# A change to a kernel

A Trainium2 kernel in raw Bass. Each change is traced through the code before it is run; then its result is given, and at the end why.

## The inputs

From the reference program:

~~~python
kernel_name = 'mk_xattn_ffn_d1_seqx_r8_4ef74f'
~~~

The reference program's inputs, by name, type and shape:

~~~text
x: float32 [32, 128, 128]
ctx_1024: float32 [32, 128, 128]
mask_BxS2_bf1: bool [32, 128]
L0_xattn_Wq: float32 [128, 128]
L0_xattn_Wkv: float32 [256, 128]
L0_xattn_Wc: float32 [128, 128]
L0_ffn_router_w: float32 [8, 128]
L0_ffn_w1: float32 [8, 512, 128]
L0_ffn_b1: float32 [8, 512]
L0_ffn_w2: float32 [8, 128, 512]
L0_ffn_b2: float32 [8, 128]
~~~

## The kernel

This version passes the check below. Parts that the changes do not touch are left out, as marked.

~~~python
from contextlib import ExitStack
import concourse.bass as bass
from concourse import mybir
F32 = mybir.dt.float32
BF16 = mybir.dt.bfloat16
U8 = mybir.dt.uint8
ALU = mybir.AluOpType
ACT = mybir.ActivationFunctionType
AX = mybir.AxisListType
P = 128
BATCH, SEQ, D = 32, 128, 128
HEADS = 16
HD = D // HEADS
PAIRS = HEADS // 2
GB = 4
GROUPS = BATCH // GB
GT = GB * SEQ
GH = GB * HEADS
EPS = 1e-5
EXPERTS, FF = 8, 512
FC = FF // P
HALF = P // 2
SLOT = 2 * HD
SIDE_ROW = 6 * SLOT
SHIFT_ROW = SIDE_ROW + 3
ROWS = SIDE_ROW + 6
Q_PARTS = (0, 0, 1, 1, 0, 2)
K_PARTS = (0, 1, 0, 1, 2, 0)
UNITS = HEADS // 4
# ... lines 30 to 36 stand in the diff
    for _ in range(3):
        bits = np.array(rest, np.float32).view(np.uint32)
        top = np.array((int(bits) & 0xFFFF0000), np.uint32).view(np.float32)
        parts.append(float(top))
        rest = np.float32(rest - top)
    return parts
def xattn_ffn(nc, x, ctx_t, mask, mask_t, wq_t, wkv_t, wc_t, router_t, w1_t, b1_t, w2_t, b2, out):
    stack = ExitStack()
    with stack:
        def sb(name, shape, dt=F32):
            return stack.enter_context(nc.sbuf_tensor(name, shape, dt))
        def ps(name, shape, dt=F32):
            return stack.enter_context(nc.psum_tensor(name, shape, dt))
        def sem(name):
            return stack.enter_context(nc.semaphore(name))
# ... lines 52 to 59 stand in the diff
        wkv_sb = sb("wkv_sb", [P, 2 * D])
# ... lines 61 to 68 stand in the diff
        var_eps = sb("var_eps", [P, GB])
        minus_half = sb("minus_half", [P, GB])
        zero = sb("zero", [P, 1])
        rstd = sb("rstd", [P, GB])
        qscale = sb("qscale", [P, GB])
        xq = sb("xq", [P, GB, D])
        xq_t = sb("xq_t", [P, GT])
        q32 = sb("q32", [P, GT])
        k32 = sb("k32", [P, GT])
        qpart = [sb(f"qpart{i}", [P, GT], BF16) for i in range(3)]
# ... lines 79 to 93 stand in the diff
        w1_sb = sb("w1_sb", [P, EXPERTS, FF])
        w2_sb = sb("w2_sb", [P, EXPERTS, FC, D])
        b1_sb = sb("b1_sb", [P, EXPERTS, FC])
        b2_sb = sb("b2_sb", [EXPERTS, D])
        iota_i = sb("iota_i", [P, EXPERTS], mybir.dt.int32)
        iota8 = sb("iota8", [P, EXPERTS])
        logits = sb("logits", [P, GB, EXPERTS])
        chosen = [sb(f"chosen{i}", [P, GB, EXPERTS]) for i in range(2)]
        tmp8 = sb("tmp8", [P, GB, EXPERTS])
        masked = sb("masked", [P, GB, EXPERTS])
        top = [sb(f"top{i}", [P, GB]) for i in range(2)]
        index = sb("index", [P, GB])
        gap = sb("gap", [P, GB])
        ratio = sb("ratio", [P, GB])
# ... lines 108 to 120 stand in the diff
        x_loaded = sem("x_loaded")
# ... lines 122 to 130 stand in the diff
        values_set = sem("values_set")
        mask_prep = sem("mask_prep")
        ln_stats = sem("ln_stats")
        ln_moments = sem("ln_moments")
        ln_var = sem("ln_var")
        ln_rstd = sem("ln_rstd")
        ln_scale = sem("ln_scale")
        xq_ready = sem("xq_ready")
        xqt_done = sem("xqt_done")
        xqt_copied = sem("xqt_copied")
        q_done = sem("q_done")
        q_copied = sem("q_copied")
        k_done = sem("k_done")
        k_masked = sem("k_masked")
        v_done = sem("v_done")
        v_copied = sem("v_copied")
        q_split = sem("q_split")
        k_split = sem("k_split")
        smax_done = sem("smax_done")
        max_taken = sem("max_taken")
        shift_split = sem("shift_split")
        shift_turned = sem("shift_turned")
        shift_copied = sem("shift_copied")
# ... lines 154 to 159 stand in the diff
        yt_copied = sem("yt_copied")
        proj_done = sem("proj_done")
        resid_done = sem("resid_done")
        out_stored = sem("out_stored")
        router_steps = sem("router_steps")
        ratio_done = sem("ratio_done")
        logits_done = sem("logits_done")
        gate_done = sem("gate_done")
        gate_copied = sem("gate_copied")
        bias_done = sem("bias_done")
        hidden_done = sem("hidden_done")
        gelu_done = sem("gelu_done")
        expert_done = sem("expert_done")
        expert_added = sem("expert_added")
        ffn_loaded = sem("ffn_loaded")
# ... lines 175 to 181 stand in the diff
        @block.sync
        def _(sp):
            sp.dma_start(mask_rows8[:], mask).then_inc(masks_loaded, 16)
            sp.dma_start(mask_cols8[:], mask_t).then_inc(masks_loaded, 16)
            sp.dma_start(xs[:, 0:GB, :], x[:, 0:GB, :]).then_inc(x_loaded, 16)
            sp.dma_start(xs[:, GB:, :], x[:, GB:, :]).then_inc(x_loaded, 16)
            sp.dma_start(wq_sb[:], wq_t).then_inc(weights_loaded, 16)
            sp.dma_start(wkv_sb[:], wkv_t).then_inc(weights_loaded, 16)
            sp.dma_start(wc_sb[:], wc_t).then_inc(weights_loaded, 16)
# ... lines 191 to 246 stand in the diff
        @block.gpsimd
        def _(pool):
            nc.gpsimd.memset(ident[:], 0.0).then_inc(ident_zero, 1)
            nc.gpsimd.memset(ident_b[:], 0.0).then_inc(ident_zero, 1)
            pool.wait_ge(ident_zero, 2)
            for m in (ident, ident_b):
                nc.gpsimd.affine_select(out=m[:], in_=m[:], compare_op=ALU.not_equal, fill=1.0, base=0,
                                        pattern=[[-1, P]], channel_multiplier=1).then_inc(ident_made, 1)
            nc.gpsimd.iota(iota_i[:], [[1, EXPERTS]], base=EXPERTS, channel_multiplier=0).then_inc(ident_made, 1)
# ... lines 256 to 262 stand in the diff
                pool.wait_ge(src_ready, g + 1)
                nc.gpsimd.tensor_tensor(parts[0][:], src[:], no_shift, ALU.add).then_inc(step, 1)
                pool.wait_ge(step, 4 * g + 1)
                nc.gpsimd.tensor_tensor(rest[:], src[:], parts[0][:], ALU.subtract).then_inc(step, 1)
                pool.wait_ge(step, 4 * g + 2)
# ... lines 268 to 285 stand in the diff
        @block.scalar
        def _(act):
            def copy_xqt(g, first=False):
                act.wait_ge(xqt_done, g + 1)
                if not first:
                    act.wait_ge(q_done, g)
                nc.scalar.activation(xq_t[:], prep[:], ACT.Copy).then_inc(xqt_copied, 1)
            def copy_q(g, first=False):
                act.wait_ge(q_done, g + 1)
                if not first:
                    act.wait_ge(q_split, 4 * g)
                nc.scalar.activation(q32[:], prep[:], ACT.Copy).then_inc(q_copied, 1)
# ... lines 298 to 313 stand in the diff
                    act.wait_ge(attn_done, n - 1 + CREDIT)
                w = HEADS * SEQ // 2
                nc.scalar.activation(probs[np_][:, u * w:(u + 1) * w],
                                     sexp[u][:].rearrange("p i h q -> p (i h q)"), ACT.Exp).then_inc(exp_done, 1)
            def copy_yt(n, first):
                act.wait_ge(yt_done, n + 1 + CREDIT)
# ... lines 320 to 355 stand in the diff
                copy_xqt(g + GROUPS, True)
                act.wait_ge(router_steps, ROUTER_STEPS * g + 10)
                nc.scalar.activation(ratio[:], gap[:], ACT.Exp).then_inc(ratio_done, 1)
                act.wait_ge(gate_done, g + 1)
                nc.scalar.activation(gate_t[:], prep[0:EXPERTS, :], ACT.Copy).then_inc(gate_copied, 1)
                for e in range(EXPERTS):
                    for c in range(FC):
                        m = FC * e + c
                        act.wait_ge(hidden_done, EXPERTS * FC * g + m + 1)
                        if e >= 2:
                            act.wait_ge(expert_done, EXPERTS * g + e - 1)
                        nc.scalar.activation(hidden[e % 2][:, c, :], hidden_ps[m % 4], ACT.Gelu,
                                             bias=b1_sb[:, e, c:c + 1]).then_inc(gelu_done, 1)
        @block.tensor
        def _(pe):
            def turn_xq(g):
                pe.wait_ge(xq_ready, GB * (g + 1))
                for b in range(GB):
                    last = nc.tensor.transpose(prep[:, b * SEQ:(b + 1) * SEQ], xq[:, b, :], ident[:])
                last.then_inc(xqt_done, 1)
            def project_q(g):
# ... lines 377 to 393 stand in the diff
                    pe.wait_ge(max_taken, 4 * UNITS * g + j - 1)
                ks = slice(b * SEQ, (b + 1) * SEQ)
                for i in range(2):
                    for hp in range(2):
                        last = nc.tensor.matmul(smax[j % 2][:, i, hp, :], qstack[gp][0:ROWS, 2 * u + i, hp, ks],
                                                kstack[gp][0:ROWS, 2 * u + i, ks], start=True, stop=True)
                last.then_inc(smax_done, 1)
            def scores_for_exp(n, b, gp, u, free):
                if free:
                    pe.wait_ge(exp_done, 2 * n + u - 1)
                ks = slice(b * SEQ, (b + 1) * SEQ)
                for i in range(4):
                    last = nc.tensor.matmul(sexp[u][:, i, :, :], kstack[gp][0:ROWS, 4 * u + i, ks],
                                            qstack[gp][0:ROWS, 4 * u + i, :, ks], start=True, stop=True)
                last.then_inc(sexp_done, 1)
            def attend(n, b, gp, first):
                pe.wait_ge(exp_done, 2 * n + 2)
# ... lines 411 to 426 stand in the diff
            for g in range(2):
                if g:
                    pe.wait_ge(q_copied, g)
                project_k(g, g)
                pe.wait_ge(k_masked, g + 1)
                turn_xq(g)
                project_q(g)
            pe.wait_ge(q_copied, 2)
            project_v(0, 0)
            stacks_ready(pe, 0, 0)
# ... lines 437 to 489 stand in the diff
            with pe.Fori(0, GROUPS) as g:
                turn_xq(g + GROUPS)
                pe.wait_ge(xqt_copied, g + GROUPS + 1)
                for b in range(GB):
                    last = nc.tensor.matmul(tail[:, b * EXPERTS:(b + 1) * EXPERTS], xq_t[:, b * SEQ:(b + 1) * SEQ],
                                            router_sb[:], start=True, stop=True)
                last.then_inc(logits_done, 1)
                def up(e):
                    for c in range(FC):
                        m = FC * e + c
                        if m >= 4:
                            pe.wait_ge(gelu_done, EXPERTS * FC * g + m - 3)
                        nc.tensor.matmul(hidden_ps[m % 4], w1_sb[:, e, c * P:(c + 1) * P], xq_t[:],
                                         start=True, stop=True).then_inc(hidden_done, 1)
                def down(e):
                    pe.wait_ge(gelu_done, EXPERTS * FC * g + FC * (e + 1))
                    if e >= 2:
                        pe.wait_ge(expert_added, (EXPERTS + 1) * GB * g + GB * e)
                    for b in range(GB):
                        for c in range(FC):
                            last = nc.tensor.matmul(expert_ps[e % 2][:, b, :], hidden[e % 2][:, c, b * SEQ:(b + 1) * SEQ],
                                                    w2_sb[:, e, c, :], start=(c == 0), stop=(c == FC - 1))
                    last.then_inc(expert_done, 1)
                up(0)
                pe.wait_ge(router_steps, ROUTER_STEPS * (g + 1) + 1)
                for b in range(GB):
                    last = nc.tensor.transpose(prep[0:EXPERTS, b * SEQ:(b + 1) * SEQ], gate[:, b, :], ident[:])
                last.then_inc(gate_done, 1)
                pe.wait_ge(gate_copied, g + 1)
                for b in range(GB):
                    last = nc.tensor.matmul(tail[:, b * D:(b + 1) * D], gate_t[:, b * SEQ:(b + 1) * SEQ], b2_sb[:],
                                            start=True, stop=True)
                last.then_inc(bias_done, 1)
# ... lines 523 to 526 left out
        @block.vector
        def _(dve):
            steps = [0]
            def step(ins):
                steps[0] += 1
                ins.then_inc(mask_prep, 1)
            dve.sem_inc(resid_done, CREDIT)
            dve.wait_ge(masks_loaded, 32)
            step(nc.vector.tensor_copy(mask_rows[:], mask_rows8[:]))
            step(nc.vector.tensor_scalar(mask_cols[:], mask_cols8[:], float(HD) ** -0.5, None, ALU.mult))
# ... lines 537 to 543 stand in the diff
                step(nc.vector.tensor_copy(query_terms[:, s, :], mask_rows[:]))
            def layernorm_stats(g, done=0):
                for b in range(GB):
                    nc.vector.bn_stats(stats[:, b, :], xs[:, GB * g + b, :]).then_inc(ln_stats, 1)
                dve.wait_ge(ln_stats, GB * (g + done + 1))
                mean_sum, mean_diff, moment_sum, diff_sq = (ln_tmp[:, i, :] for i in range(4))
                nc.vector.tensor_tensor(mean_sum, stats[:, :, 1], stats[:, :, 4], ALU.add).then_inc(ln_moments, 1)
                nc.vector.tensor_tensor(mean_diff, stats[:, :, 1], stats[:, :, 4], ALU.subtract).then_inc(ln_moments, 1)
                nc.vector.tensor_tensor(moment_sum, stats[:, :, 2], stats[:, :, 5], ALU.add).then_inc(ln_moments, 1)
                dve.wait_ge(ln_moments, 6 * (g + done) + 3)
# ... lines 554 to 559 left out
            def layernorm_apply(g, first=False, done=0):
                dve.wait_ge(ln_rstd, g + done + 1)
                if done:
                    nc.vector.tensor_copy(qscale[:], rstd[:]).then_inc(ln_scale, 1)
                else:
                    nc.vector.tensor_tensor(qscale[:], rstd[:], mask_cols[:, bass.ds(GB * g, GB)], ALU.mult).then_inc(ln_scale, 1)
                dve.wait_ge(ln_scale, g + done + 1)
                if not first:
                    dve.wait_ge(xqt_done, g + done)
                for b in range(GB):
                    nc.vector.tensor_scalar(xq[:, b, :], xs[:, GB * g + b, :], mean[:, b:b + 1], qscale[:, b:b + 1],
# ... lines 571 to 604 stand in the diff
                dve.wait_ge(proj_done, n + 1 + CREDIT)
                nc.vector.tensor_tensor(xs[:, n, :], xs[:, n, :], tail[:, 0:D], ALU.add).then_inc(resid_done, 1)
            dve.wait_ge(x_loaded, 32)
            for g in range(2):
# ... lines 609 to 636 stand in the diff
            nc.vector.tensor_copy(iota8[:], iota_i[:]).then_inc(router_steps, 1)
            with dve.Fori(0, GROUPS) as g:
                dve.wait_ge(resid_done, BATCH + CREDIT)
                layernorm_stats(g, GROUPS)
                layernorm_apply(g, False, GROUPS)
                count = [0]
                def did(ins, wait=True):
                    count[0] += 1
                    ins.then_inc(router_steps, 1)
                    if wait:
# ... lines 647 to 651 left out
                did(nc.vector.tensor_copy(logits[:], tail[:, 0:GB * EXPERTS].rearrange("p (b e) -> p b e", b=GB)))
                for k, src in enumerate((logits, masked)):
                    did(nc.vector.tensor_reduce(top[k][:], src[:], AX.X, ALU.max))
                    if k:
                        did(nc.vector.tensor_tensor(gap[:], top[1][:], top[0][:], ALU.subtract))
                    did(nc.vector.tensor_tensor(tmp8[:], src[:], wide(top[k]), ALU.is_equal))
# ... lines 658 to 667 left out
                did(nc.vector.reciprocal(share[0][:], index[:]))
# ... lines 669 to 674 left out
                for b in range(GB):
                    nc.vector.tensor_tensor(xs[:, GB * g + b, :], xs[:, GB * g + b, :], tail[:, b * D:(b + 1) * D],
# ... lines 677 to 684 left out
def kernel(x, ctx_1024, mask_BxS2_bf1, L0_xattn_Wq, L0_xattn_Wkv, L0_xattn_Wc, L0_ffn_router_w, L0_ffn_w1, L0_ffn_b1,
# ... lines 686 to 692 left out
    def pair_columns(w_t):
        return w_t.reshape(D, PAIRS, 2, HD).transpose(0, 2, 3, 1).reshape(D, D)
    x, ctx = np.asarray(x), np.asarray(ctx_1024)
    mask = np.asarray(mask_BxS2_bf1).view(np.uint8)
    wkv_t = np.asarray(L0_xattn_Wkv).T
    arrays = {
        "x": lay(x.transpose(1, 0, 2)),
        "ctx_t": lay(ctx.transpose(2, 0, 1).reshape(D, BATCH * SEQ)),
        "mask": lay(mask.reshape(GROUPS, GT)),
# ... lines 702 to 707 left out
        "b1_t": lay(np.asarray(L0_ffn_b1).reshape(EXPERTS, FC, P).transpose(2, 0, 1)),
        "w2_t": lay(np.asarray(L0_ffn_w2).reshape(EXPERTS, D, FC, P).transpose(3, 0, 2, 1)),
# ... lines 710 to 714 left out
    out = nc.dram_tensor("out_dram", (SEQ, BATCH, D), mb.dt.float32, kind="ExternalOutput").ap()
# ... lines 716 to 718 left out
~~~

## The check

Each version is built for the chip and then run in the instruction-level simulator with its race detector on. The run must end, and the outputs must be finite and agree with the reference within bounds. A version can fail by a data race, a semaphore race, a deadlock, NaN or inf, wrong values, a read of memory that it has not written, or a refusal by the build. The simulator fills memory that was never written with NaN and refuses most reads of bytes that still belong to an earlier tile.

## Change 1, to the kernel above

~~~diff
--- before.py
+++ after.py
@@ -30,7 +30,9 @@
 UW = 4 * SEQ
 ROUTER_STEPS = 19
 CREDIT = 1
-S1_SPREAD = (6, 5, 5, 0)
+RING = 3
+LOOPED = 6
+HEADROOM = 32
 def bf16_parts(value):
     import numpy as np
     rest, parts = np.float32(value), []
@@ -52,8 +54,6 @@
         xs = sb("xs", [P, BATCH, D])
         mask_rows8 = sb("mask_rows8", [GROUPS, GT], U8)
         mask_rows = sb("mask_rows", [GROUPS, GT], BF16)
-        key_terms = sb("key_terms", [GROUPS, 6, GT], BF16)
-        query_terms = sb("query_terms", [GROUPS, 6, GT], BF16)
         mask_cols8 = sb("mask_cols8", [P, BATCH], U8)
         mask_cols = sb("mask_cols", [P, BATCH])
         wq_sb = sb("wq_sb", [P, D])
@@ -61,8 +61,8 @@
         wc_sb = sb("wc_sb", [P, D])
         ident = sb("ident", [P, P])
         ident_b = sb("ident_b", [P, P], BF16)
-        ctx_sb = [sb(f"ctx{i}", [P, GT]) for i in range(2)]
-        kmask = [sb(f"kmask{i}", [P, GT], BF16) for i in range(2)]
+        ctx_sb = [sb(f"ctx{i}", [P, GT]) for i in range(RING)]
+        kmask = [sb(f"kmask{i}", [P, GT], BF16) for i in range(RING)]
         stats = sb("stats", [P, GB, 6])
         mean = sb("mean", [P, GB])
         ln_tmp = sb("ln_tmp", [P, 4, GB])
@@ -79,15 +79,17 @@
         kpart = [sb(f"kpart{i}", [P, GT], BF16) for i in range(3)]
         qrest = sb("qrest", [P, GT])
         krest = sb("krest", [P, GT])
-        qstack = [sb(f"qstack{i}", [P, PAIRS, 2, GT], BF16) for i in range(2)]
-        kstack = [sb(f"kstack{i}", [P, PAIRS, GT], BF16) for i in range(2)]
-        negmax = sb("negmax", [P, PAIRS, 2, GB])
-        shift = sb("shift", [P, 3, GH], BF16)
-        shift_rest = sb("shift_rest", [P, GH])
-        shift_t = sb("shift_t", [P, 2, SEQ], BF16)
+        qstack = [sb(f"qstack{i}", [P, PAIRS, 2, GT], BF16) for i in range(RING)]
+        kstack = [sb(f"kstack{i}", [P, PAIRS, GT], BF16) for i in range(RING)]
+        negmax = sb("negmax", [P, PAIRS, 2])
+        shift = [sb(f"shift{i}", [P, 3, HEADS], BF16) for i in range(2)]
+        shift_rest = sb("shift_rest", [P, HEADS])
+        shift_t = [sb(f"shift_t{i}", [3 * HEADS, SEQ], BF16) for i in range(2)]
         probs = [sb(f"probs{i}", [P, HEADS * SEQ]) for i in range(2)]
-        values = [sb(f"values{i}", [P, GB, HEADS, HD + 1]) for i in range(2)]
+        key_terms, query_terms = (t[0:GROUPS, 0:3 * GT].bitcast(BF16).rearrange("g (s t) -> g s t", s=6) for t in probs)
+        values = [sb(f"values{i}", [P, GB, HEADS, HEADROOM]) for i in range(RING)]
         denom = sb("denom", [P, HEADS])
+        attn_t = sb("attn_t", [P, HEADS // 4, SEQ])
         y = sb("y", [P, HEADS, HD])
         y_t = sb("y_t", [P, SEQ])
         router_sb = sb("router_sb", [P, EXPERTS])
@@ -108,13 +110,14 @@
         share = [sb(f"share{i}", [P, GB]) for i in range(2)]
         gate = sb("gate", [P, GB, EXPERTS])
         gate_t = sb("gate_t", [EXPERTS, GT])
-        hidden = [sb(f"hidden{i}", [P, FC, GT]) for i in range(2)]
+        hidden = [probs[i][:].rearrange("p (c t) -> p c t", c=FC) for i in range(2)]
         smax = [ps(f"smax{i}", [P, 2, 2, SEQ]) for i in range(2)]
         sexp = [ps(f"sexp{i}", [P, 4, 2, SEQ]) for i in range(2)]
         prep = ps("prep", [P, GT])
         tail = ps("tail", [P, GT])
         shift_ps = prep[:].bitcast(BF16)
-        attn_ps = tail[:, 0:HEADS * (HD + 1)].rearrange("p (h c) -> p h c", c=HD + 1)
+        attn_ps = tail[:].rearrange("p (h q) -> p h q", q=SEQ)
+        heads_ps = tail[:].rearrange("p (h c) -> p h c", c=HEADROOM)
         key_terms_d = nc.dram_tensor("key_terms_d", [GROUPS, 6, GT], BF16, kind="Internal").ap()
         query_terms_d = nc.dram_tensor("query_terms_d", [GROUPS, 6, GT], BF16, kind="Internal").ap()
         mask_d = nc.dram_tensor("mask_d", [GROUPS, GT], BF16, kind="Internal").ap()
@@ -122,9 +125,9 @@
         weights_loaded = sem("weights_loaded")
         masks_loaded = sem("masks_loaded")
         terms_stored = sem("terms_stored")
-        ctx_loaded = [sem(f"ctx_loaded{i}") for i in range(2)]
-        stacks_loaded = [sem(f"stacks_loaded{i}") for i in range(2)]
-        shift_loaded = sem("shift_loaded")
+        ctx_loaded = [sem(f"ctx_loaded{i}") for i in range(RING)]
+        stacks_loaded = [sem(f"stacks_loaded{i}") for i in range(RING)]
+        shift_loaded = [sem(f"shift_loaded{i}") for i in range(2)]
         ident_zero = sem("ident_zero")
         ident_made = sem("ident_made")
         cleared = sem("cleared")
@@ -154,6 +157,8 @@
         sexp_done = sem("sexp_done")
         exp_done = sem("exp_done")
         attn_done = sem("attn_done")
+        attn_copied = sem("attn_copied")
+        heads_done = sem("heads_done")
         denom_done = sem("denom_done")
         y_ready = sem("y_ready")
         yt_done = sem("yt_done")
@@ -175,7 +180,9 @@
         STACK_DMAS = len(K_PARTS) + 2 * len(Q_PARTS) + 2
         neg = bf16_parts(-1e9)
         def stacks_ready(eng, g, gp):
-            eng.wait_ge(stacks_loaded[gp], 16 * STACK_DMAS * ((g - gp) // 2 + 1))
+            eng.wait_ge(stacks_loaded[gp], 16 * STACK_DMAS * ((g - gp) // RING + 1))
+        def ctx_ready(eng, g, gp):
+            eng.wait_ge(ctx_loaded[gp], 32 * ((g - gp) // RING + 1))
         hidden_ps = [sexp[i][:].rearrange("p i h q -> p (i h q)")[:, k * GT:(k + 1) * GT] for i in range(2) for k in range(2)]
         expert_ps = [smax[i][:].rearrange("p i h q -> p (i h) q") for i in range(2)]
         block = stack.enter_context(nc.Block())
@@ -191,56 +198,67 @@
             for dst, src in ((router_sb, router_t), (w1_sb, w1_t), (w2_sb, w2_t), (b1_sb, b1_t), (b2_sb, b2)):
                 sp.dma_start(dst[:], src).then_inc(ffn_loaded, 16)
             sp.wait_ge(mask_prep, 10)
-            sp.dma_start(key_terms_d, key_terms[:]).then_inc(terms_stored, 16)
-            sp.dma_start(query_terms_d, query_terms[:]).then_inc(terms_stored, 16)
+            sp.dma_start(key_terms_d, key_terms).then_inc(terms_stored, 16)
+            sp.dma_start(query_terms_d, query_terms).then_inc(terms_stored, 16)
             sp.dma_start(mask_d, mask_rows[:]).then_inc(terms_stored, 16)
             sp.wait_ge(terms_stored, 48)
             def load_ctx(g, gp):
                 sp.dma_start(ctx_sb[gp][:], ctx_t[:, bass.ds(g * GT, GT)]).then_inc(ctx_loaded[gp], 16)
                 sp.dma_start(kmask[gp][:], mask_d[bass.ds(g, 1), :].to_broadcast([P, GT])).then_inc(ctx_loaded[gp], 16)
-            def stack_keys(gp):
-                for slot, part in enumerate(K_PARTS):
-                    rows = kstack[gp][SLOT * slot:SLOT * (slot + 1)]
-                    sp.dma_start(rows, kpart[part][:]).then_inc(stacks_loaded[gp], 16)
-            def stack_queries(gp):
-                for slot, part in enumerate(Q_PARTS):
-                    for hp in range(2):
-                        row = SLOT * slot + HD * hp
-                        sp.dma_start(qstack[gp][row:row + HD, :, hp, :],
-                                     qpart[part][HALF * hp:HALF * (hp + 1), :]).then_inc(stacks_loaded[gp], 16)
-            def load_stacks(g, gp, reuse):
-                if reuse:
-                    sp.wait_ge(sexp_done, 8 * (g - 1))
+            def stack_part(gp, part, step, g):
+                sp.wait_ge(k_split if step == "k" else q_split, 4 * g + (1, 3, 4)[part])
+                for slot in range(len(K_PARTS)):
+                    if step == "k" and K_PARTS[slot] == part:
+                        sp.dma_start(kstack[gp][SLOT * slot:SLOT * (slot + 1)], kpart[part][:]).then_inc(stacks_loaded[gp], 16)
+                    if step == "q" and Q_PARTS[slot] == part:
+                        for hp in range(2):
+                            row = SLOT * slot + HD * hp
+                            sp.dma_start(qstack[gp][row:row + HD, :, hp, :],
+                                         qpart[part][HALF * hp:HALF * (hp + 1), :]).then_inc(stacks_loaded[gp], 16)
+            def load_terms(g, gp):
                 for tile, terms, copies in ((kstack[gp], key_terms_d, PAIRS), (qstack[gp], query_terms_d, HEADS)):
                     src = terms[bass.ds(g, 1), :, :].rearrange("g s t -> (g s) t").rearrange("s (o t) -> s o t", o=1)
                     sp.dma_start(tile[SIDE_ROW:ROWS], src.to_broadcast([6, copies, GT])).then_inc(stacks_loaded[gp], 16)
-                sp.wait_ge(k_split, 4 * (g + 1))
-                stack_keys(gp)
-                sp.wait_ge(q_split, 4 * (g + 1))
-                stack_queries(gp)
-            def load_shift(g, gp):
-                sp.wait_ge(shift_copied, 2 * (g + 1))
-                rows = qstack[gp][SHIFT_ROW:ROWS].rearrange("s i h t -> s (i h t)")
-                sp.dma_start(rows[0:2, :], shift_t[:, 0, :]).then_inc(shift_loaded, 16)
-                sp.dma_start(rows[2:3, :], shift_t[0:GH, 1, :]).then_inc(shift_loaded, 16)
+            def load_shift(n, g, gp, b):
+                sp.wait_ge(shift_copied, n + 1)
+                rows = qstack[gp][SHIFT_ROW:ROWS].rearrange("s i h t -> s (i h) t")
+                sp.dma_start(rows[:, :, b * SEQ:(b + 1) * SEQ], shift_t[b % 2][:]).then_inc(shift_loaded[b % 2], 16)
             load_ctx(0, 0)
             load_ctx(1, 1)
-            sp.wait_ge(cleared, 2)
-            load_stacks(0, 0, False)
-            load_stacks(1, 1, False)
-            load_shift(0, 0)
+            sp.wait_ge(cleared, RING)
+            for g in range(2):
+                load_terms(g, g)
+                for side in "kq":
+                    for part in range(3):
+                        stack_part(g, part, side, g)
+            for b in range(GB - 1):
+                load_shift(b, 0, 0, b)
             def group(g, gp, next_group, second_next):
+                ahead, two_ahead = (gp + 1) % RING, (gp + 2) % RING
                 if second_next:
-                    sp.wait_ge(v_copied, g + 1)
-                    load_ctx(g + 2, gp)
+                    load_ctx(g + 2, two_ahead)
+                    sp.wait_ge(sexp_done, 8 * g + 2)
+                    load_terms(g + 2, two_ahead)
+                load_shift(GB * g + 3, g, gp, 3)
                 if second_next:
-                    load_stacks(g + 2, gp, True)
+                    for part in range(3):
+                        stack_part(two_ahead, part, "k", g + 2)
                 if next_group:
-                    load_shift(g + 1, 1 - gp)
-            with sp.Fori(0, GROUPS // 2 - 1) as it:
-                for gp in range(2):
-                    group(2 * it + gp, gp, True, True)
+                    load_shift(GB * g + 4, g + 1, ahead, 0)
+                if second_next:
+                    stack_part(two_ahead, 0, "q", g + 2)
+                if next_group:
+                    load_shift(GB * g + 5, g + 1, ahead, 1)
+                if second_next:
+                    for part in (1, 2):
+                        stack_part(two_ahead, part, "q", g + 2)
+                if next_group:
+                    load_shift(GB * g + 6, g + 1, ahead, 2)
+            with sp.Fori(0, LOOPED // RING) as it:
+                for gp in range(RING):
+                    group(RING * it + gp, gp, True, True)
             group(GROUPS - 2, 0, True, False)
+            group(GROUPS - 1, 1, False, False)
             sp.wait_ge(expert_added, GROUPS * (EXPERTS + 1) * GB)
             sp.dma_start(out, xs[:]).then_inc(out_stored, 16)
             sp.wait_ge(out_stored, 16)
@@ -256,7 +274,7 @@
             nc.gpsimd.memset(minus_half[:], -0.5).then_inc(ident_made, 1)
             nc.gpsimd.memset(zero[:], 0.0).then_inc(ident_made, 1)
             pool.wait_ge(ident_made, 5)
-            for i in range(2):
+            for i in range(RING):
                 nc.gpsimd.memset(values[i][:], 1.0).then_inc(values_set, 1)
             no_shift = zero[:].to_broadcast([P, GT])
             def split(g, src, parts, rest, src_ready, step):
@@ -268,18 +286,18 @@
                 nc.gpsimd.tensor_tensor(parts[1][:], rest[:], no_shift, ALU.add).then_inc(step, 1)
                 pool.wait_ge(step, 4 * g + 3)
                 nc.gpsimd.tensor_tensor(parts[2][:], rest[:], parts[1][:], ALU.subtract).then_inc(step, 1)
-            def splits(g, reuse):
+            def splits(g, gp, reuse):
                 pool.wait_ge(ln_var, g + 1)
                 nc.gpsimd.tensor_tensor(rstd[:], var_eps[:], minus_half[:], ALU.pow).then_inc(ln_rstd, 1)
                 if reuse:
-                    stacks_ready(pool, g - 1, reuse - 1)
+                    stacks_ready(pool, g - 1, (gp - 1) % RING)
                 split(g, k32, kpart, krest, k_masked, k_split)
                 split(g, q32, qpart, qrest, q_copied, q_split)
-            splits(0, 0)
-            splits(1, 1)
-            with pool.Fori(0, GROUPS // 2 - 1) as it:
-                for gp in range(2):
-                    splits(2 * it + gp + 2, 2 - gp)
+            splits(0, 0, False)
+            splits(1, 1, True)
+            with pool.Fori(0, LOOPED // RING) as it:
+                for gp in range(RING):
+                    splits(RING * it + gp + 2, (gp + 2) % RING, True)
             with pool.Fori(0, GROUPS) as g:
                 pool.wait_ge(ln_var, GROUPS + g + 1)
                 nc.gpsimd.tensor_tensor(rstd[:], var_eps[:], minus_half[:], ALU.pow).then_inc(ln_rstd, 1)
@@ -298,16 +316,19 @@
             def copy_v(g, gp, first=False):
                 act.wait_ge(v_done, g + 1)
                 if not first:
-                    act.wait_ge(attn_done, 4 * (g - 1) + CREDIT)
+                    act.wait_ge(attn_done, 4 * (g - 1))
                 nc.scalar.activation(values[gp][:, :, :, 0:HD],
                                      prep[:].rearrange("p (b h d) -> p b h d", b=GB, d=HD),
                                      ACT.Copy).then_inc(v_copied, 1)
-            def copy_shift(g, first=False):
-                act.wait_ge(shift_turned, g + 1)
-                if not first:
-                    act.wait_ge(shift_loaded, 32 * g)
-                nc.scalar.activation(shift_t[:, 0, :], shift_ps[:, 0:SEQ], ACT.Copy).then_inc(shift_copied, 1)
-                nc.scalar.activation(shift_t[0:GH, 1, :], shift_ps[0:GH, SEQ:2 * SEQ], ACT.Copy).then_inc(shift_copied, 1)
+            def copy_shift(n, b, first=False):
+                act.wait_ge(shift_turned, n + 1)
+                if not first:
+                    act.wait_ge(shift_loaded[b % 2], 16 * ((n - b % 2) // 2))
+                nc.scalar.activation(shift_t[b % 2][:], shift_ps[0:3 * HEADS, 0:SEQ], ACT.Copy).then_inc(shift_copied, 1)
+            def copy_attn(n):
+                act.wait_ge(attn_done, n + 1 + CREDIT)
+                act.wait_ge(heads_done, n + CREDIT)
+                nc.scalar.activation(attn_t[:], attn_ps, ACT.Copy).then_inc(attn_copied, 1)
             def exp(n, np_, u, free):
                 act.wait_ge(sexp_done, 2 * n + u + 1)
                 if free:
@@ -320,36 +341,36 @@
                 if not first:
                     act.wait_ge(proj_done, n + CREDIT)
                 nc.scalar.activation(y_t[:], tail[:, 0:SEQ], ACT.Copy).then_inc(yt_copied, 1)
-            act.wait_ge(values_set, 2)
+            act.wait_ge(values_set, RING)
             for g in range(2):
                 copy_xqt(g, g == 0)
                 copy_q(g, g == 0)
             copy_v(0, 0, True)
-            copy_shift(0, True)
+            for b in range(GB - 1):
+                copy_shift(b, b, b < 2)
             for u in range(2):
                 exp(0, 0, u, False)
-            def group(g, gp, next_group, second_next, start=False):
+            def group(g, gp, next_group, second_next):
                 for b in range(GB):
                     n = GB * g + b
-                    last = b == GB - 1 and not next_group
-                    if b == GB - 1:
-                        if next_group:
-                            copy_shift(g + 1)
-                        copy_yt(n, False)
-                    if not last:
+                    more = b < GB - 1 or next_group
+                    copy_attn(n)
+                    if more:
                         exp(n + 1, (b + 1) % 2, 0, True)
-                    if b < GB - 1:
-                        copy_yt(n, False)
-                    if not last:
+                    if b == 0 or next_group:
+                        copy_shift(n + 3, (b + 3) % GB)
+                    copy_yt(n, False)
+                    if more:
                         exp(n + 1, (b + 1) % 2, 1, True)
-                    if b == 0 and next_group:
-                        copy_v(g + 1, 1 - gp, False)
                     if b == 1 and second_next:
                         copy_xqt(g + 2)
+                    if b == 1 and second_next:
                         copy_q(g + 2)
-            with act.Fori(0, GROUPS // 2 - 1) as it:
-                for gp in range(2):
-                    group(2 * it + gp, gp, True, True)
+                    if b == 3 and next_group:
+                        copy_v(g + 1, (gp + 1) % RING)
+            with act.Fori(0, LOOPED // RING) as it:
+                for gp in range(RING):
+                    group(RING * it + gp, gp, True, True)
             group(GROUPS - 2, 0, True, False)
             group(GROUPS - 1, 1, False, False)
             with act.Fori(0, GROUPS) as g:
@@ -377,17 +398,17 @@
                 pe.wait_ge(xqt_copied, g + 1)
                 nc.tensor.matmul(prep[:], wq_sb[:], xq_t[:], start=True, stop=True).then_inc(q_done, 1)
             def project_k(g, gp):
-                pe.wait_ge(ctx_loaded[gp], 32 * ((g - gp) // 2 + 1))
+                ctx_ready(pe, g, gp)
                 nc.tensor.matmul(prep[:], wkv_sb[:, 0:D], ctx_sb[gp][:], start=True, stop=True).then_inc(k_done, 1)
             def project_v(g, gp):
                 for b in range(GB):
                     last = nc.tensor.matmul(prep[:, b * D:(b + 1) * D], ctx_sb[gp][:, b * SEQ:(b + 1) * SEQ],
                                             wkv_sb[:, D:2 * D], start=True, stop=True)
                 last.then_inc(v_done, 1)
-            def turn_shift(g):
-                pe.wait_ge(shift_split, 4 * (g + 1))
-                nc.tensor.transpose(shift_ps[:, 0:SEQ], shift[:, 0:2, :].rearrange("p s c -> p (s c)"), ident_b[:])
-                nc.tensor.transpose(shift_ps[0:GH, SEQ:2 * SEQ], shift[:, 2, :], ident_b[:]).then_inc(shift_turned, 1)
+            def turn_shift(n, b):
+                pe.wait_ge(shift_split, 4 * (n + 1))
+                nc.tensor.transpose(shift_ps[0:3 * HEADS, 0:SEQ], shift[b % 2][:].rearrange("p s c -> p (s c)"),
+                                    ident_b[:]).then_inc(shift_turned, 1)
             def scores_for_max(g, gp, j, free):
                 b, u = divmod(j, UNITS)
                 if free:
@@ -411,16 +432,22 @@
                 if not first:
                     pe.wait_ge(resid_done, n + CREDIT)
                 for h in range(HEADS):
-                    last = nc.tensor.matmul(attn_ps[:, h, :], probs[b % 2][:, h * SEQ:(h + 1) * SEQ],
-                                            values[gp][:, b, h, :], start=True, stop=True)
+                    rows = slice(HEADROOM * (h % 4), HEADROOM * (h % 4 + 1))
+                    last = nc.tensor.matmul(attn_ps[rows, h // 4, :], values[gp][:, b, h, :],
+                                            probs[b % 2][:, h * SEQ:(h + 1) * SEQ], start=True, stop=True)
                 last.then_inc(attn_done, 1)
+            def turn_heads(n):
+                pe.wait_ge(attn_copied, n + 1)
+                for c in range(HEADS // 4):
+                    last = nc.tensor.transpose(tail[:, c * P:(c + 1) * P], attn_t[:, c, :], ident[:])
+                last.then_inc(heads_done, 1)
             def turn_y(n):
                 pe.wait_ge(y_ready, n + 1)
                 nc.tensor.transpose(tail[:, 0:SEQ], y[:].rearrange("p h d -> p (h d)"), ident[:]).then_inc(yt_done, 1)
             def project_y(n):
                 pe.wait_ge(yt_copied, n + 1)
                 nc.tensor.matmul(tail[:, 0:D], y_t[:], wc_sb[:], start=True, stop=True).then_inc(proj_done, 1)
-            for begun in (attn_done, yt_done, proj_done):
+            for begun in (attn_done, heads_done, yt_done, proj_done):
                 pe.sem_inc(begun, CREDIT)
             pe.wait_ge(weights_loaded, 48)
             pe.wait_ge(ident_made, 2)
@@ -437,53 +464,60 @@
             for j in range(4 * UNITS):
                 scores_for_max(0, 0, j, j >= 2)
             pe.wait_ge(v_copied, 1)
-            turn_shift(0)
-            pe.wait_ge(shift_loaded, 32)
+            for b in range(GB - 1):
+                if b:
+                    pe.wait_ge(shift_copied, b)
+                turn_shift(b, b)
+            pe.wait_ge(shift_loaded[0], 16)
             for u in range(2):
                 scores_for_exp(0, 0, 0, u, False)
-            def group(g, gp, next_group, second_next, start=False):
-                j = 0
+            def group(g, gp, next_group, second_next):
+                ahead, two_ahead = (gp + 1) % RING, (gp + 2) % RING
                 for b in range(GB):
                     n = GB * g + b
-                    attend(n, b, gp, start and b == 0)
-                    ngp, nb = (gp, b + 1) if b < GB - 1 else (1 - gp, 0)
                     more = b < GB - 1 or next_group
-                    if b == GB - 1 and next_group:
-                        turn_shift(g + 1)
-                    if b < GB - 1:
+                    ngp, nb = (gp, b + 1) if b < GB - 1 else (ahead, 0)
+                    attend(n, b, gp, False)
+                    if more:
+                        pe.wait_ge(shift_loaded[nb % 2], 16 * ((n + 1 - nb % 2) // 2 + 1))
                         scores_for_exp(n + 1, nb, ngp, 0, True)
-                    turn_y(n)
                     if next_group:
                         if b == 0:
-                            stacks_ready(pe, g + 1, 1 - gp)
-                        for _ in range(S1_SPREAD[b]):
-                            scores_for_max(g + 1, 1 - gp, j, True)
-                            j += 1
-                    if b < GB - 1:
+                            stacks_ready(pe, g + 1, ahead)
+                        for u in range(2):
+                            scores_for_max(g + 1, ahead, UNITS * b + u, True)
+                    turn_heads(n)
+                    if b == 0:
+                        pe.wait_ge(v_copied, g + 1)
+                    elif b == 1 and second_next:
+                        pe.wait_ge(k_masked, g + 3)
+                    elif b == 2 and second_next:
+                        pe.wait_ge(q_copied, g + 3)
+                    elif next_group:
+                        pe.wait_ge(shift_copied, n + 3)
+                    if b == 0 or next_group:
+                        turn_shift(n + 3, (b + 3) % GB)
+                    if more:
                         scores_for_exp(n + 1, nb, ngp, 1, True)
+                    if next_group:
+                        scores_for_max(g + 1, ahead, UNITS * b + 2, True)
+                    turn_y(n)
+                    if b < 2 and second_next or b == 3 and next_group:
+                        pe.wait_ge(shift_copied, n + 4)
+                    if b == 0 and second_next:
+                        project_k(g + 2, two_ahead)
+                    if b == 1 and second_next:
+                        turn_xq(g + 2)
+                    if b == 3 and next_group:
+                        project_v(g + 1, ahead)
+                    if next_group:
+                        scores_for_max(g + 1, ahead, UNITS * b + 3, True)
                     project_y(n)
-                    if b == 0 and next_group:
-                        pe.wait_ge(shift_copied, 2 * (g + 1))
-                        project_v(g + 1, 1 - gp)
-                        if second_next:
-                            pe.wait_ge(v_copied, g + 2)
-                            project_k(g + 2, gp)
                     if b == 1 and second_next:
-                        pe.wait_ge(k_masked, g + 3)
-                        turn_xq(g + 2)
                         project_q(g + 2)
-                    if b == 2 and next_group:
-                        if second_next:
-                            pe.wait_ge(q_copied, g + 3)
-                        else:
-                            pe.wait_ge(v_copied, g + 2)
-                    if b == GB - 1 and next_group:
-                        pe.wait_ge(shift_loaded, 32 * (g + 2))
-                        for u in range(2):
-                            scores_for_exp(n + 1, nb, ngp, u, True)
-            with pe.Fori(0, GROUPS // 2 - 1) as it:
-                for gp in range(2):
-                    group(2 * it + gp, gp, True, True)
+            with pe.Fori(0, LOOPED // RING) as it:
+                for gp in range(RING):
+                    group(RING * it + gp, gp, True, True)
             group(GROUPS - 2, 0, True, False)
             group(GROUPS - 1, 1, False, False)
             pe.wait_ge(ffn_loaded, 5 * 16)
@@ -537,7 +571,7 @@
             step(nc.vector.memset(key_terms[:, 3:6, :], 1.0))
             step(nc.vector.memset(query_terms[:, 3:6, :], 0.0))
             dve.wait_ge(mask_prep, 4)
-            for i in range(2):
+            for i in range(RING):
                 nc.vector.memset(qstack[i][:].bitcast(mybir.dt.uint32), 0).then_inc(cleared, 1)
             for s in range(3):
                 step(nc.vector.tensor_scalar(key_terms[:, s, :], mask_rows[:], -neg[s], neg[s], ALU.mult, ALU.add))
@@ -571,34 +605,35 @@
                                             ALU.subtract, ALU.mult).then_inc(xq_ready, 1)
             def mask_k(g, gp, first=False):
                 dve.wait_ge(k_done, g + 1)
-                dve.wait_ge(ctx_loaded[gp], 32 * ((g - gp) // 2 + 1))
+                ctx_ready(dve, g, gp)
                 if not first:
                     dve.wait_ge(k_split, 4 * g)
                 nc.vector.tensor_tensor(k32[:], prep[:], kmask[gp][:], ALU.mult).then_inc(k_masked, 1)
             def take_max(g, j):
                 b, u = divmod(j, UNITS)
                 dve.wait_ge(smax_done, 4 * UNITS * g + j + 1)
-                dst = negmax[:, 2 * u:2 * u + 2, :, b]
+                dst = negmax[:, 2 * u:2 * u + 2, :]
                 nc.vector.tensor_reduce(dst, smax[j % 2][:], AX.X, ALU.max, negate=True).then_inc(max_taken, 1)
-            def split_shift(g, first=False):
-                dve.wait_ge(max_taken, 4 * UNITS * (g + 1))
-                if not first:
-                    dve.wait_ge(shift_turned, g)
-                src = negmax[:].rearrange("p i h b -> p (i h b)")
-                nc.vector.tensor_copy(shift[:, 0, :], src).then_inc(shift_split, 1)
-                dve.wait_ge(shift_split, 4 * g + 1)
-                nc.vector.tensor_tensor(shift_rest[:], src, shift[:, 0, :], ALU.subtract).then_inc(shift_split, 1)
-                dve.wait_ge(shift_split, 4 * g + 2)
-                nc.vector.tensor_copy(shift[:, 1, :], shift_rest[:]).then_inc(shift_split, 1)
-                dve.wait_ge(shift_split, 4 * g + 3)
-                nc.vector.tensor_tensor(shift[:, 2, :], shift_rest[:], shift[:, 1, :], ALU.subtract).then_inc(shift_split, 1)
+            def split_shift(n, b, first=False):
+                dve.wait_ge(max_taken, UNITS * (n + 1))
+                if not first:
+                    dve.wait_ge(shift_turned, n - 1)
+                src = negmax[:].rearrange("p i h -> p (i h)")
+                part = shift[b % 2]
+                nc.vector.tensor_copy(part[:, 0, :], src).then_inc(shift_split, 1)
+                dve.wait_ge(shift_split, 4 * n + 1)
+                nc.vector.tensor_tensor(shift_rest[:], src, part[:, 0, :], ALU.subtract).then_inc(shift_split, 1)
+                dve.wait_ge(shift_split, 4 * n + 2)
+                nc.vector.tensor_copy(part[:, 1, :], shift_rest[:]).then_inc(shift_split, 1)
+                dve.wait_ge(shift_split, 4 * n + 3)
+                nc.vector.tensor_tensor(part[:, 2, :], shift_rest[:], part[:, 1, :], ALU.subtract).then_inc(shift_split, 1)
             def normalise(n, first=False):
-                dve.wait_ge(attn_done, n + 1 + CREDIT)
-                nc.vector.reciprocal(denom[:], attn_ps[:, :, HD]).then_inc(denom_done, 1)
+                dve.wait_ge(heads_done, n + 1 + CREDIT)
+                nc.vector.reciprocal(denom[:], heads_ps[:, :, HD]).then_inc(denom_done, 1)
                 dve.wait_ge(denom_done, n + 1)
                 if not first:
                     dve.wait_ge(yt_done, n + CREDIT)
-                nc.vector.tensor_tensor(y[:], attn_ps[:, :, 0:HD],
+                nc.vector.tensor_tensor(y[:], heads_ps[:, :, 0:HD],
                                         denom[:].rearrange("p (h o) -> p h o", o=1).to_broadcast([P, HEADS, HD]),
                                         ALU.mult).then_inc(y_ready, 1)
             def residual(n):
@@ -609,28 +644,29 @@
                 layernorm_stats(g)
                 mask_k(g, g, g == 0)
                 layernorm_apply(g, g == 0)
-            for j in range(4 * UNITS):
-                take_max(0, j)
-            split_shift(0, True)
-            def group(g, gp, next_group, second_next, start=False):
-                j = 0
+            for b in range(GB):
+                for u in range(UNITS):
+                    take_max(0, UNITS * b + u)
+                split_shift(b, b, b < 2)
+            def group(g, gp, next_group, second_next):
                 for b in range(GB):
                     n = GB * g + b
-                    normalise(n, start and b == 0)
                     if next_group:
-                        for _ in range(S1_SPREAD[b]):
-                            take_max(g + 1, j)
-                            j += 1
-                        if b == 2:
-                            split_shift(g + 1)
+                        for u in range(2):
+                            take_max(g + 1, UNITS * b + u)
+                    normalise(n)
+                    if next_group:
+                        for u in range(2, UNITS):
+                            take_max(g + 1, UNITS * b + u)
+                        split_shift(n + GB, b)
                     residual(n)
                     if b == 0 and second_next:
                         layernorm_stats(g + 2)
-                        mask_k(g + 2, gp)
+                        mask_k(g + 2, (gp + 2) % RING)
                         layernorm_apply(g + 2)
-            with dve.Fori(0, GROUPS // 2 - 1) as it:
-                for gp in range(2):
-                    group(2 * it + gp, gp, True, True)
+            with dve.Fori(0, LOOPED // RING) as it:
+                for gp in range(RING):
+                    group(RING * it + gp, gp, True, True)
             group(GROUPS - 2, 0, True, False)
             group(GROUPS - 1, 1, False, False)
             assert steps[0] == 10
~~~

### Trace

1. The hunks in order.
- Constants: `S1_SPREAD` goes. `RING = 3`, `LOOPED = 6` and `HEADROOM = 32` arrive.
- SBUF: `ctx_sb`, `kmask`, `qstack`, `kstack` and `values` go to three slots. `negmax` becomes one batch wide. `shift` and `shift_t` become pairs, and `attn_t` is new. `key_terms`, `query_terms` and `hidden` become views of `probs`.
- PSUM: `attn_ps` is now [128, 4, 128] over `tail`, and `heads_ps` is a second view of it.
- Semaphores: `ctx_loaded` and `stacks_loaded` x3, `shift_loaded` x2, `attn_copied` and `heads_done` new.
- SP: stacks are loaded part by part, terms separately, shifts per batch.
- Pool: `splits` takes a ring slot.
- ACT: `copy_shift` per batch, `copy_attn` new, group order changed.
- PE: `turn_shift(n, b)`, transposed `attend`, `turn_heads` new, preamble and group order changed.
- DVE: `split_shift(n, b)` per batch, `normalise` from `heads_ps`, preamble and group order changed.

2. Space. The large items per partition, in bytes: `xs` 16384, `qstack` 49152, `kstack` 24576, `probs` 16384, `values` 24576, `w1_sb` and `w2_sb` 32768, `ctx_sb` and `kmask` 9216. The q/k work tiles (`xq`, `xq_t`, `q32`, `k32`, both rests, six parts) come to 18432. With the small tiles the total is about 204000, against about 212800 usable. The margin is near 9 KB, so it fits.

3. Are the aliased views ordered? `t[0:GROUPS, 0:3 * GT].bitcast(BF16)` gives 3072 = 6*512 elements, which is the right size. The first `exp` into `probs` needs `sexp_done`, which needs stacks that SP loads only after `sp.wait_ge(terms_stored, 48)`. That orders it. `hidden` is first written by Gelu after `hidden_done`. The FFN follows `resid_done` of all batches, hence every `attend`.

4. New attention layout. The stationary operand is `values[gp][:, b, h, :]`, 128x32, and the moving one is 128x128. The output sits on partitions 32*(h%4), a legal column tile, at columns 128*(h//4). Each matmul has `start=True` and nothing accumulates, so cleared bits do no harm. After `turn_heads`, column c*128 + 32*(h%4) + k is head 4c + h%4, as `heads_ps` reads it. Column HD was set to 1.0 by Pool and so holds the row sum.

5. Slot reuse in the ring. `load_ctx(g + 2, two_ahead)` has no wait of its own. SP has by then passed `shift_copied >= 4g+3`, whose transpose follows `project_v(g-1)` on PE, so slot g-1 is free. `load_terms` waits `sexp_done >= 8g+2`, past all reads of slot g-1. Threshold 320 per turn matches STACK_DMAS = 6+12+2 = 20. Groups 6 and 7 use slots 0 and 1, which agrees with g mod 3.

6. The `prep` bank in a group. b=0 waits `v_copied`, then `shift_copied >= n+4` before `project_k`. b=1 waits `k_masked`, b=2 `q_copied`, b=3 `shift_copied >= n+3`. In group 0 the previous user is `turn_shift(2)`, which `v_copied >= 1` does not cover. However, `attend(0)` waits `exp_done >= 2`, and those exps follow `copy_shift(2)` on ACT, a strict FIFO engine. The suspicion is weak.

7. Now the preamble, DVE against PE. DVE runs:
`for b in range(GB):` / `for u in range(UNITS): take_max(0, UNITS * b + u)` / `split_shift(b, b, b < 2)`.
With UNITS = 4 the order is takes 0..3, split 0, takes 4..7, split 1, takes 8..11, split 2, takes 12..15, split 3. Splits 0 and 1 skip the turned wait. Split 2 has first=False, so `dve.wait_ge(shift_turned, n - 1)` asks for `shift_turned >= 1`. `max_taken` is 12 at that point.

8. Who raises `shift_turned`? Only `turn_shift` does, on PE. The credit loop covers `attn_done, heads_done, yt_done, proj_done`, not this semaphore. PE's preamble runs
`for j in range(4 * UNITS): scores_for_max(0, 0, j, j >= 2)`, then `pe.wait_ge(v_copied, 1)`, and only then the loop holding `turn_shift(0, 0)`. All sixteen units must therefore be issued before the first turn.

9. The waits by hand: `pe.wait_ge(max_taken, 4 * UNITS * g + j - 1)` with g = 0.
- j=2 needs 1, which is met.
- j=12 needs 11, which is met.
- j=13 needs 12, met by take 11.
- j=14 needs 13, which is take 12.

Take 12 stands behind split 2 on DVE, and split 2 waits for `turn_shift(0)`, which stands behind j=14 and j=15 on PE. The waits form a ring: PE at j=14 waits for DVE, and DVE waits for PE.

10. Could anything break the ring? `max_taken` is raised only by `take_max`. Two `smax` buffers let PE run two units ahead, which reaches j=13 and no further. Each engine executes its own block in order. ACT waits at `copy_shift(0)` for `shift_turned >= 1`, and SP waits at its first `load_shift` for `shift_copied`, so neither helps. In the old code `split_shift(0, True)` came after all sixteen takes and waited for no turn, so the ring is new.

11. Steady state, briefly. In a group, `split_shift(n + 4)` needs `shift_turned >= n+3`, supplied by the PE iteration n-1. The fault is confined to the preamble.

12. Weighing. The floor division by 3 in the looped waits is an expression the builder may or may not fold; nothing printed decides it. No race was found ahead of the stall. The preamble cycle is certain on every schedule and is met before any attention output, so the forecast is a hang with PE at unit 14 and DVE at the split of batch 2.

Verdict before the run: it deadlocks (chance of passing: 3 in 100).

### Result

The version deadlocked.

~~~text
DeadlockException: Deadlock detected!
simulate(): machine quiescent with 32 timeline(s) still parked — deadlock:
  core 0 I-127: parked on SemWait { wait: SyncWait { sync_type: semaphore, id: 137, ant_name: Some("shift_copied"), wait_mode: sem_ge_imm, wait_value: Some(1), wait_reg: None }, receive_overhead_ns: 0 }
  core 0 I-1354: parked on SemWait { wait: SyncWait { sync_type: semaphore, id: 134, ant_name: Some("max_taken"), wait_mode: sem_ge_imm, wait_value: Some(13), wait_reg: None }, receive_overhead_ns: 29 }
  core 0 I-3324: parked on SemWait { wait: SyncWait { sync_type: semaphore, id: 136, ant_name: Some("shift_turned"), wait_mode: sem_ge_imm, wait_value: Some(1), wait_reg: None }, receive_overhead_ns: 7 }
[cut]
~~~

## Trying a fix

Steps 7 to 10 found it: I-1354 is PE's unit 14 parked on `max_taken` 13, I-3324 is DVE's split 2 on `shift_turned` 1, and I-127 is SP's wait for `shift_copied` 1. One-batch `negmax` pins DVE's order, so PE must turn each batch between units.

~~~diff
--- before.py
+++ after.py
@@ -464,9 +464,12 @@
             for j in range(4 * UNITS):
                 scores_for_max(0, 0, j, j >= 2)
-            pe.wait_ge(v_copied, 1)
-            for b in range(GB - 1):
-                if b:
-                    pe.wait_ge(shift_copied, b)
-                turn_shift(b, b)
+                b, u = divmod(j - UNITS, UNITS)
+                if b >= 0 and u == UNITS - 1:
+                    if b:
+                        pe.wait_ge(shift_copied, b)
+                    else:
+                        pe.wait_ge(v_copied, 1)
+                    turn_shift(b, b)
+            pe.wait_ge(shift_copied, GB - 1)
             pe.wait_ge(shift_loaded[0], 16)
             for u in range(2):
@@ -478,4 +481,6 @@
                     more = b < GB - 1 or next_group
                     ngp, nb = (gp, b + 1) if b < GB - 1 else (ahead, 0)
+                    if b == 0:
+                        pe.wait_ge(v_copied, g + 1)
                     attend(n, b, gp, False)
                     if more:
~~~

Turns 0, 1 and 2 follow units 7, 11 and 15, so splits 2 and 3 find their counts. The stall hid a race: ACT issues `copy_v(g + 1)` after the exps that the next `attend` counts, so `v_copied` is now waited first. The wait for three `shift_copied` settles step 6's `prep` doubt. All awaited copies depend only on work already issued. An unseen fault in the looped groups remains the risk. Chance of passing: 80 in 100.

The patched version passed the check.

The pass confirms that the preamble cycle is gone; the patched version was not run on a chip. The message names no engine, and `act.wait_ge(shift_turned, n + 1)` in `copy_shift(0)` also asks for 1, so giving I-3324 to DVE is likely, not shown. The ring does not rest on that line: I-1354 shows that take 12 never completed, and split 2 stands before it on DVE with a wait for a turn that PE had not issued. The patch cures the stall. The try says that PE must turn each batch between units, which is too strict: only turn 0 has to come before unit 14. With `shift_turned` at 1, split 2 and takes 12 to 15 can run, so turns 1 and 2 could stay after the loop, and in the patch turn 2 does follow the last unit. The patch's `shift_copied` wait also holds the first exp scores behind copy 2. Neither added wait was tested alone; the one for `v_copied` could also end the preceding group.

## Why change 1 failed

The deciding rule comes from the code: each stream meets its waits in program order, and waits by which streams depend on each other in a ring never clear. Before the change `split_shift(0, True)` followed all sixteen takes and skipped the turned wait. The Trainium skill's page on debugging hangs lists unsatisfiable semaphore waits as a cause of hangs, so a chip would hang too (not run).

The trace in hindsight. Steps 7 to 9 decided it, and they hold: j = 13 needs 12 takes, which DVE reaches, and j = 14 needs 13, which it does not.

Step 12 left open whether floor division by 3 builds, and step 2 rested on a rounded total. The build reached the simulator, which settles both. Step 11's claim that this cycle is confined to the preamble agrees with the pass, since the patched version ran through the groups.

Step 6 called its suspicion about `prep` weak. The patched version adds a wait there, so the pass does not tell whether the order of ACT alone was enough. The trace did not follow `values` across a group boundary, where `copy_v(g + 1)` comes after the exps that the next `attend` counts. The patch put a wait there before any run had reached that place, so no run shows a race at it.

To carry over. When a per-group step with one handshake is split into per-batch steps, walk both engines' preambles together: a new reuse wait on one engine can need an instruction that the other still issues after a loop throttled by the first.
